# A change to a kernel

A Trainium2 kernel in raw Bass. Each change is traced through the code before it is run; then its result is given, and at the end why.

## The inputs

From the reference program:

~~~python
kernel_name = 'mk_lm_tower_d1_tok_ids768_r4_ff0b1b'
~~~

The reference program's inputs, by name, type and shape:

~~~text
x: int32 [8, 256]
L0_tok_emb: float32 [8000, 192]
L0_tok_Wq: float32 [192, 768]
L0_tok_bq: float32 [768]
L0_tok_Wk: float32 [192, 768]
L0_tok_bk: float32 [768]
L0_tok_Wv: float32 [192, 768]
L0_tok_bv: float32 [768]
L0_tok_Wo: float32 [768, 192]
L0_tok_bo: float32 [192]
L0_tok_W1: float32 [192, 768]
L0_tok_b1: float32 [768]
L0_tok_W2: float32 [768, 192]
L0_tok_b2: float32 [192]
L0_tok_ln1_w: float32 [256, 192]
L0_tok_ln1_b: float32 [256, 192]
L0_tok_ln2_w: float32 [256, 192]
L0_tok_ln2_b: float32 [256, 192]
L0_attn_qkv_w: float32 [576, 192]
L0_attn_qkv_b: float32 [576]
L0_attn_proj_w: float32 [192, 192]
L0_attn_proj_b: float32 [192]
L0_attn_q_norm_w: float32 [16]
L0_attn_k_norm_w: float32 [16]
L0_ffn_gamma_in: float32 [192]
L0_ffn_slots1: float32 [8, 16, 192]
L0_ffn_gamma2: float32 [8, 192]
L0_ffn_w_slot2: float32 [8, 192, 768]
L0_ffn_w1: float32 [8, 4, 192, 1024]
L0_ffn_b1: float32 [8, 4, 1024]
L0_ffn_w2: float32 [8, 4, 512, 192]
L0_ffn_b2: float32 [8, 4, 192]
~~~

## The kernel

This version passes the check below. Parts that the changes do not touch are left out, as marked.

~~~python
from contextlib import ExitStack
import numpy as np
import concourse.bass as bass
from concourse import mybir
ALU = mybir.AluOpType
ACT = mybir.ActivationFunctionType
AX = mybir.AxisListType
F32 = mybir.dt.float32
BF16 = mybir.dt.bfloat16
U32 = mybir.dt.uint32
P = 128
BATCH, SEQ, DIM = 8, 256, 192
HALF = DIM // 2
AUG = HALF + 1
TILES = BATCH * SEQ // P
TPS = SEQ // P
TOK_HID = 768
HC = TOK_HID // P
HEADS, HDIM = 12, 16
QUADS, QH = 3, 4
PARTS = 6
KS = PARTS * HDIM
KM = KS + 2 * QH
SUM = HDIM
GROUP = 64
GPS = SEQ // GROUP
NGROUPS = BATCH * GPS
E1, S1, E2 = 8, 16, 4
MEAN = 4
HID = 512
REST = DIM - P
BUFS = 8
EARLY = 4
ROWS = 4
W = 2
WIDE = 4
STEPS = BATCH // W
ROOT = float(DIM) ** 0.5
# ... lines 39 to 43 left out
ds = bass.ds
# ... lines 45 to 50 left out
class Shared:
    def __init__(self):
        self.t = {}
        self.own, self.before = [], []
# ... lines 55 to 57 left out
        self.before, self.before_scope = self.own, self.own_scope
        self.own, self.own_scope = [], ExitStack()
    def stage_semaphore(self, semaphore):
        s = self.own_scope.enter_context(semaphore)
# ... lines 62 to 66 left out
def fold_weights(nc, g):
    g.next_stage()
    with ExitStack() as ctx:
        sb = lambda name, shape, dt=F32: ctx.enter_context(nc.sbuf_tensor(name, shape, dt))
        sem = lambda name: g.stage_semaphore(nc.semaphore(name))
# ... lines 72 to 74 left out
        w1_t = sb("w1_t", [P, HC, DIM + 1])
        wo = sb("wo", [P, HC, DIM])
        w2 = sb("w2", [P, HC, DIM])
# ... lines 78 to 83 stand in the diff
        slots_rn = sb("slots_rn", [P, 1])
        loaded_qk = sem("loaded_qk")
        loaded_v = sem("loaded_v")
# ... lines 87 to 89 left out
        zeroed = sem("zeroed")
# ... lines 91 to 95 left out
        slots_normed = sem("slots_normed")
# ... lines 97 to 113 left out
        def _(pool):
            pool.dma_start(g.ids[:, :], g.d["ids"]).then_inc(g.ids_loaded, 16)
            nc.gpsimd.memset(g.ident[:, :], 0.0).then_inc(ident_zeroed, 1)
            nc.gpsimd.memset(g.average[:, :], 1.0 / MEAN).then_inc(masks_zeroed, 1)
# ... lines 118 to 141 left out
        def _(act):
# ... lines 143 to 145 left out
            act.dma_start(slots_raw[:, :], g.d["slots1"]).then_inc(loaded_slots, 16)
            nc.scalar.preload_act_table_set(EXP_LN)
            act.wait_ge(loaded_slots, 16)
            nc.scalar.activation(slots_sq[:, :], slots_raw[:, :], ACT.Square,
                                 accum_out=slots_ss[:, :]).then_inc(slots_squared, 1)
# ... lines 151 to 155 left out
            nc.scalar.activation(slots_rn[:, :], slots_ln[:, :], ACT.Exp, scale=-0.5).then_inc(slots_rooted, 1)
        @block.tensor
        def _(pe):
# ... lines 159 to 163 left out
                last.then_inc(folded, 1)
            pe.wait_ge(zeroed, 1)
            pe.wait_ge(row_set, 1)
# ... lines 167 to 177 stand in the diff
                    bank = g.ps[2 + 2 * n + c]
                    for j in range(HC):
                        last = nc.tensor.matmul(bank[0:AUG, 0:DIM], lhs[:, j, c * HALF:c * HALF + AUG],
                                                rhs[:, j, :], start=(j == 0), stop=(c == 0 and j == HC - 1))
                    if c == 1:
                        last = nc.tensor.matmul(bank[0:AUG, 0:DIM], last_row[:, :], tail_bias[:, n, :],
# ... lines 184 to 186 left out
        def _(dve):
# ... lines 188 to 192 left out
            nc.vector.memset(last_row[:, :], 0.0).then_inc(zeroed, 1)
            nc.vector.memset(g.mean_all[:, :], 1.0 / P).then_inc(g.consts_set, 1)
            dve.wait_ge(zeroed, 1)
            nc.vector.memset(last_row[:, HALF:AUG], 1.0).then_inc(row_set, 1)
            for s in range(WIDE):
                nc.vector.memset(g.xt[s][HALF:AUG, :, :], 1.0).then_inc(g.ones_set, 1)
# ... lines 199 to 212 stand in the diff
    with ExitStack() as ctx:
        def sb(name, shape, dt=F32):
            return [ctx.enter_context(nc.sbuf_tensor(f"{name}{s}", shape, dt)) for s in range(WIDE)]
        sem = lambda name: g.stage_semaphore(nc.semaphore(name))
# ... lines 217 to 226 left out
        bn = sb("bn", [P, TPS, 6])
        one = lambda name, shape: ctx.enter_context(nc.sbuf_tensor(name, shape, F32))
# ... lines 229 to 239 left out
        def at(i, s, per=1, n=1):
            return (WIDE * i + s) * per + n
# ... lines 242 to 256 left out
        def _(pool):
# ... lines 258 to 273 left out
            for r in range(2):
                for s in range(2):
                    rows = g.k_t[s][KS:KM, :, :].rearrange("p (q h) n -> p q h n", h=QH)
# ... lines 277 to 292 left out
            def turn(i, ahead):
                for s in range(WIDE):
                    pe.wait_ge(tok["placed"], at(i, s))
                    if ahead:
                        pe.wait_ge(tok["gelued"], WIDE * (i - 1) + s + 1)
                    for c in range(2):
                        for t in range(TPS):
                            last = nc.tensor.transpose(
                                g.ps[2 * s][0:HALF, c * SEQ + t * P:c * SEQ + (t + 1) * P],
                                placed[s][:, t, c * HALF:(c + 1) * HALF], g.ident[:, :])
                    last.then_inc(tok["turned"], 1)
# ... lines 304 to 381 left out
            def root(i, which):
                n = norms(i, which)
                act.wait_ge(tok["var_ready"], n)
                nc.scalar.activation(log_var[:, :], neg_var[:, :], ACT.Ln, bias=g.eps5[:, :], scale=-1.0
                                     ).then_inc(tok["logged"], 1)
                act.wait_ge(tok["logged"], n)
                nc.scalar.activation(rstd[:, :], log_var[:, :], ACT.Exp, scale=-0.5).then_inc(tok["rooted"], 1)
# ... lines 389 to 508 left out
def attention(nc, g):
    g.next_stage()
    QK = 2 * TPS * HEADS
    with ExitStack() as ctx:
        sb = lambda name, shape, dt=F32: ctx.enter_context(nc.sbuf_tensor(name, shape, dt))
        sem = lambda name: g.stage_semaphore(nc.semaphore("att_" + name))
        q_t, k_t, val, ident_b, weight = g.q_t, g.k_t, g.val, g.ident_b, g.qk_weight
        bn = sb("att_bn", [P, TPS, 6])
        mv = sb("att_mv", [P, TPS, 2])
        log_v = sb("att_log", [P, TPS])
# ... lines 519 to 534 left out
        x_t, mixed_t = g.xt[0:2], g.xt[2]
        S = {n: sem(n) for n in (
            "stats", "mean_var", "logged", "rooted", "normed", "x_turned", "x_kept", "qk_made", "v_made",
            "v_kept", "squared", "summed", "rms_logged", "rms_rooted", "scaled", "weighted", "part1",
            "rem1", "part2", "part3", "q_copied", "k_copied", "filled", "fill_kept_v", "fill_kept_s",
            "max_scored", "maxed", "max_hi", "max_rem", "max_lo", "max_turned", "max_kept",
            "scored", "exped", "mixed", "out_kept", "out_turned", "inverted", "divided", "mixed_turned",
# ... lines 542 to 842 left out
        def _(dve):
# ... lines 844 to 941 left out
            def keep_max(n, s, q):
                count = QUADS * n + q
# ... lines 944 to 957 left out
            def add(n):
# ... lines 959 to 963 left out
            def body(n, s, first=False, stat=True, make=True, fill=True):
# ... lines 965 to 1001 left out
        def _(pool):
            def weigh(n):
                for t in range(TPS):
                    pool.wait_ge(S["scaled"], 2 * n + t + 1)
                    q_part = qk[:, 2 * t * HEADS:(2 * t + 1) * HEADS, :]
                    nc.gpsimd.tensor_tensor(q_part, q_part,
                                            weight[:, :].unsqueeze(1).broadcast_to((P, HEADS, HDIM)), ALU.mult
                                            ).then_inc(S["weighted"], 1)
# ... lines 1010 to 1012 left out
            def body(n, s, first=False, stat=True, make=True, fill=True):
                if make:
                    weigh(n + 2)
            schedule(pool, prologue, body, lambda n, s: None)
# ... lines 1017 to 1267 stand in the diff
                load_slot2(sp, g, 0, s)
            for n in range(EARLY):
                load_expert(sp, g, n)
# ... lines 1271 to 1279 stand in the diff
def load_expert(sp, g, n):
    b = n % BUFS
    sp.dma_start(g.w1[b][:, :], g.d["w1"][n // E2, n % E2]).then_inc(g.w1_loaded[b], 16)
    sp.dma_start(g.w2[b][:, :, :], g.d["w2e"][n // E2, n % E2]).then_inc(g.w2_loaded[b], 16)
def second_slots(nc, g):
    g.next_stage()
    with ExitStack() as ctx:
        def sb(name, shape, dt=F32):
            return [ctx.enter_context(nc.sbuf_tensor(f"ss_{name}{s}", shape, dt)) for s in range(W)]
        sem = lambda name: g.stage_semaphore(nc.semaphore("ss_" + name))
        mean_k = sb("mean_k", [HALF, 2, P])
        square = sb("square", [P, DIM])
        ss = sb("ss", [P, E2])
        log_s = sb("log_s", [P, E2])
        factor = sb("factor", [P, E2])
        se = sb("se", [P, E2, DIM])
        weight, loaded = g.w_slot2, g.w_slot2_loaded
        S = {n: [sem(f"{n}{s}") for s in range(W)] for n in (
            "means", "made", "squared", "logged", "rooted", "normed", "turned", "kept_v", "kept_s")}
# ... lines 1299 to 1321 left out
        def _(pe):
# ... lines 1323 to 1332 left out
            def turn(i, s):
                pe.wait_ge(S["normed"][s], i + 1)
                pe.wait_ge(S["kept_v"][s], i)
                pe.wait_ge(S["kept_s"][s], i)
                for c in range(2):
                    for e in range(E2):
                        last = nc.tensor.transpose(g.ps[4 * s + 2 + c][0:HALF, e * P:(e + 1) * P],
                                                   se[s][:, e, c * HALF:(c + 1) * HALF], g.ident[:, :])
                last.then_inc(S["turned"][s], 1)
# ... lines 1342 to 1348 left out
        def _(act):
            def root(i, s):
                act.wait_ge(S["made"][s], i + 1)
                for e in range(E2):
                    act.wait_ge(S["squared"][s], E2 * i + e)
                    nc.scalar.activation(square[s][:, :],
                                         g.ps[4 * s + e // 2][:, (e % 2) * DIM:(e % 2 + 1) * DIM], ACT.Square,
                                         accum_out=ss[s][:, e:e + 1]).then_inc(S["squared"][s], 1)
                act.wait_ge(S["squared"][s], E2 * (i + 1))
                nc.scalar.activation(log_s[s][:, :], ss[s][:, :], ACT.Ln, scale=1.0 / DIM,
                                     bias=g.eps_dim[:, :]).then_inc(S["logged"][s], 1)
                act.wait_ge(S["logged"][s], i + 1)
                nc.scalar.activation(factor[s][:, :], log_s[s][:, :], ACT.Exp, scale=-0.5
                                     ).then_inc(S["rooted"][s], 1)
            def keep(i, s):
                act.wait_ge(S["turned"][s], i + 1)
                nc.scalar.nop(nofuse=True)
                nc.scalar.copy(dest(i, s, 1), source(s, 1)).then_inc(S["kept_s"][s], 1)
# ... lines 1367 to 1376 left out
            def keep(i, s):
                dve.wait_ge(S["turned"][s], i + 1)
                nc.vector.nop(nofuse=True)
                nc.vector.tensor_copy(dest(i, s, 0), source(s, 0)).then_inc(S["kept_v"][s], 1)
# ... lines 1381 to 1387 left out
def second_dispatch(nc, g):
    g.next_stage()
    with ExitStack() as ctx:
        def sb(name, shape, dt=F32):
            return [ctx.enter_context(nc.sbuf_tensor(f"sd_{name}{s}", shape, dt)) for s in range(W)]
        sem = lambda name: g.stage_semaphore(nc.semaphore("sd_" + name))
        yn = sb("yn", [P, GPS, DIM])
        yn_t = [w[:, :, 0:GPS * P] for w in g.w_slot2]
        logits = sb("logits", [P, GPS, P])
# ... lines 1397 to 1402 left out
        comb = sb("comb", [P, GPS, P])
        disp_t = sb("disp_t", [P, GPS, P])
        disp = sb("disp", [P, GPS, P])
        S = {n: sem(n) for n in (
            "yn_turned", "yn_kept_s", "yn_kept_v", "logits_made", "masked", "row_maxed",
            "row_exped", "row_inverted", "combined", "logits_turned", "col_maxed", "col_exped",
            "col_inverted", "dispatched", "disp_turned", "disp_kept", "weights_made", "weights_kept",
            "inputs_kept_s", "inputs_kept_v")}
        fetched = [sem(f"fetched{s}") for s in range(W)]
        inputs_made = [sem(f"inputs_made{s}") for s in range(W)]
        at = lambda i, s, per=1: (W * i + s + 1) * per
# ... lines 1414 to 1568 left out
        def sb(name, shape, dt=F32):
            return [ctx.enter_context(nc.sbuf_tensor(f"ex_{name}{u}", shape, dt)) for u in range(2)]
# ... lines 1571 to 1573 left out
        rows = [ctx.enter_context(nc.sbuf_tensor(f"ex_rows{u}", [P, DIM], F32)) for u in range(ROWS)]
        g.w1 += [ctx.enter_context(nc.sbuf_tensor(f"w1_{b}", [P, 3 * HID], F32)) for b in range(EARLY, BUFS)]
        g.w2 += [ctx.enter_context(nc.sbuf_tensor(f"w2_{b}", [P, HID // P, DIM], F32)) for b in range(EARLY, BUFS)]
        S = {n: sem(n) for n in ("hidden", "gelued", "acted", "made", "kept")}
# ... lines 1578 to 1653 left out
            def keep(n):
                dve.wait_ge(S["made"], n + 1)
                if n >= ROWS:
                    dve.wait_ge(written[n % ROWS], 16 * (n // ROWS))
                nc.vector.tensor_copy(rows[n % ROWS][:, :], out_bank(n)[:, 0:DIM]).then_inc(S["kept"], 1)
# ... lines 1659 to 1667 left out
def combine(nc, g):
    g.next_stage()
    with ExitStack() as ctx:
        def sb(name, shape, dt=F32):
            return [ctx.enter_context(nc.sbuf_tensor(f"co_{name}{s}", shape, dt)) for s in range(WIDE)]
        sem = lambda name: g.stage_semaphore(nc.semaphore("co_" + name))
        rows = sb("rows", [P, GPS, DIM])
        mix = sb("mix", [P, SEQ])
        final = sb("final", [P, TPS, DIM])
        S = {n: sem(n) for n in ("biased_even", "biased_odd", "fetched", "added")}
        mixed = [sem(f"mixed{s}") for s in range(WIDE)]
        stored = [sem(f"stored{s}") for s in range(WIDE)]
        at = lambda i, s: WIDE * i + s + 1
# ... lines 1681 to 1725 left out
        def _(sp):
            g.clear_before(sp)
            with sp.Fori(0, BATCH // WIDE) as i:
                for s in range(WIDE):
                    sp.wait_ge(S["added"], at(i, s))
                    sp.dma_start(g.out[:, ds((WIDE * i + s) * TPS, TPS), :], final[s][:, :, :]
                                 ).then_inc(stored[s], 16)
            for s in range(WIDE):
                sp.wait_ge(stored[s], 16 * BATCH // WIDE)
def tower(nc, d, out):
    g = Shared()
    g.d, g.out = d, out
    with ExitStack() as ctx:
        sb = lambda name, shape, dt=F32: ctx.enter_context(nc.sbuf_tensor(name, shape, dt))
        sem = lambda name: ctx.enter_context(nc.semaphore(name))
        g.psum = ctx.enter_context(nc.psum_tensor("banks", [P, 8, 512], F32))
        g.ps = [g.psum[:, n, :] for n in range(8)]
        g.h = sb("h", [P, TILES, DIM])
        g.ident = sb("ident", [P, P])
        g.average = sb("average", [P, P // MEAN])
# ... lines 1746 to 1752 stand in the diff
        g.w2_loaded = [sem(f"w2_loaded{b}") for b in range(BUFS)]
        g.scratch = nc.dram_tensor("rows_scratch", (E1, E2, P, DIM), F32, kind="Internal").ap()
        g.ids_loaded, g.gathered, g.operands_loaded = sem("ids_loaded"), sem("gathered"), sem("operands_loaded")
        g.ident_made, g.masks_made, g.consts_set = sem("ident_made"), sem("masks_made"), sem("consts_set")
        g.folds_ready, g.ones_set = sem("folds_ready"), sem("ones_set")
        def operands(scope, names):
            for n in names:
                g.t[n] = scope.enter_context(nc.sbuf_tensor(n + "_sb", list(d[n].shape), F32))[
# ... lines 1761 to 1781 left out
        g.yn = sb("yn_all", [P, NGROUPS, DIM])
        g.w_slot2 = [sb(f"w_slot2_{s}", [HALF, 2, E2 * DIM]) for s in range(W)]
        g.w_slot2_loaded = [sem(f"w_slot2_loaded{s}") for s in range(W)]
        g.comb_t = sb("comb_t", [P, BATCH * SEQ])
        g.means_t = sb("means_t", [HALF, 2, E1, NGROUPS, MEAN])
# ... lines 1787 to 1845 left out
~~~

## The check

Each version is built for the chip and then run in the instruction-level simulator with its race detector on. The run must end, and the outputs must be finite and agree with the reference within bounds. A version can fail by a data race, a semaphore race, a deadlock, NaN or inf, wrong values, a read of memory that it has not written, or a refusal by the build. The simulator fills memory that was never written with NaN and refuses most reads of bytes that still belong to an earlier tile.

## Change 1, to the kernel above

~~~diff
--- before.py
+++ after.py
@@ -78,6 +78,7 @@
         tail_bias = sb("tail_bias", [1, 2, DIM])
         last_row = sb("last_row", [1, AUG])
         slots_raw = sb("slots_raw", [P, DIM])
+        slots_two = sb("slots_two", [P, 2 * DIM])
         slots_sq = sb("slots_sq", [P, DIM])
         slots_ss = sb("slots_ss", [P, 1])
         slots_ln = sb("slots_ln", [P, 1])
@@ -167,11 +168,11 @@
             pe.wait_ge(loaded_bias, 16)
             for n, (lhs, rhs, loaded) in enumerate(((wv_t, wo, loaded_v), (w1_t, w2, loaded_1))):
                 if n == 1:
-                    pe.wait_ge(slots_normed, 1)
+                    pe.wait_ge(slots_normed, 2)
                     pe.wait_ge(g.ident_made, 1)
-                    for c in range(2):
-                        last = nc.tensor.transpose(g.ps[6][0:HALF, c * P:(c + 1) * P],
-                                                   slots_raw[:, c * HALF:(c + 1) * HALF], g.ident[:, :])
+                    for c in range(3):
+                        last = nc.tensor.transpose(g.ps[6][:, c * P:(c + 1) * P],
+                                                   slots_two[:, c * P:(c + 1) * P], g.ident[:, :])
                     last.then_inc(slots_turned, 1)
                 pe.wait_ge(loaded, 32)
                 for c in range(2):
@@ -199,14 +200,15 @@
             for n, fold in enumerate((g.qk_fold, g.vo_fold, g.mlp_fold)):
                 if n == 1:
                     dve.wait_ge(slots_rooted, 1)
-                    nc.vector.tensor_scalar(slots_raw[:, :], slots_raw[:, :], slots_rn[:, :], ROOT, ALU.mult,
-                                            ALU.mult).then_inc(slots_normed, 1)
+                    for c in range(2):
+                        nc.vector.tensor_scalar(slots_two[:, c * DIM:(c + 1) * DIM], slots_raw[:, :], slots_rn[:, :],
+                                                ROOT, ALU.mult, ALU.mult).then_inc(slots_normed, 1)
                 for c in range(2):
                     dve.wait_ge(folded, 2 * n + c + 1)
                     nc.vector.tensor_copy(fold[:, c, :], g.ps[2 * n + c][0:AUG, 0:fold.shape[2]]
                                           ).then_inc(g.folds_ready, 1)
             dve.wait_ge(slots_turned, 1)
-            nc.vector.tensor_copy(g.phi_t[:, :, :], g.ps[6][0:HALF, 0:2 * P].rearrange("p (c n) -> p c n", c=2)
+            nc.vector.tensor_copy(g.phi_t[:, :, :], g.ps[6][:, 0:3 * P].rearrange("p (c n) -> p c n", c=3)
                                   ).then_inc(g.folds_ready, 1)
 def token_mixer(nc, g):
     g.next_stage()
@@ -1017,251 +1019,268 @@
 def first_slots(nc, g):
     g.next_stage()
     with ExitStack() as ctx:
-        def sb(name, shape, dt=F32):
-            return [ctx.enter_context(nc.sbuf_tensor(f"fs_{name}{s}", shape, dt)) for s in range(WIDE)]
+        def sb(name, shape, count):
+            return [ctx.enter_context(nc.sbuf_tensor(f"fs_{name}{s}", shape, F32)) for s in range(count)]
         sem = lambda name: g.stage_semaphore(nc.semaphore("fs_" + name))
-        bn = sb("bn", [P, TPS, 6])
         one = lambda name, shape: ctx.enter_context(nc.sbuf_tensor("fs_" + name, shape, F32))
-        mv = one("mv", [P, WIDE * TPS, 2])
-        log_v = one("log_v", [P, WIDE * TPS])
-        factor = one("factor", [P, WIDE * TPS])
-        centred = sb("centred", [P, TPS, DIM])
-        x = sb("x", [P, TPS, DIM])
-        x_t = sb("x_t", [HALF, 2, SEQ])
-        neg_slot = sb("neg_slot", [P, GPS])
-        neg_tok = sb("neg_tok", [P, TPS])
-        disp_t = sb("disp_t", [P, SEQ])
-        disp_sum = sb("disp_sum", [P, GPS])
-        comb = sb("comb", [P, TPS, P])
-        comb_sum = sb("comb_sum", [P, TPS])
-        comb_inv = sb("comb_inv", [P, TPS])
-        disp = sb("disp", [P, GPS, P])
-        square = sb("square", [P, DIM])
-        slot_ss = sb("slot_ss", [P, GPS])
-        eps_part = sb("eps_part", [P, GPS])
-        slot_var = sb("slot_var", [P, GPS])
-        slot_log = sb("slot_log", [P, GPS])
-        slot_fac = sb("slot_fac", [P, GPS])
-        yn = sb("yn", [P, GPS, DIM])
-        mean_rows = sb("mean_rows", [P, DIM])
+        NX, NC = 4, 3
+        bn = one("bn", [P, BATCH, TPS, 6])
+        mv = one("mv", [P, BATCH * TPS, 2])
+        log_v = one("log_v", [P, BATCH * TPS])
+        factor = one("factor", [P, BATCH * TPS])
+        centred = sb("centred", [P, TPS, DIM], 2)
+        x = sb("x", [P, TPS * (DIM + 1)], NX)
+        x_t = sb("x_t", [P, 3, P], 2)
+        neg_slot = one("neg_slot", [P, BATCH, GPS])
+        neg_tok = one("neg_tok", [P, BATCH, TPS])
+        disp_t = sb("disp_t", [P, SEQ], 2)
+        comb = sb("comb", [P, TPS, P], NC)
+        comb_sum = one("comb_sum", [P, BATCH, TPS])
+        comb_inv = one("comb_inv", [P, BATCH, TPS])
+        disp = sb("disp", [P, TPS, P], 2)
+        square = one("square", [P, GPS, DIM])
+        slot_sum = one("slot_sum", [P, BATCH, GPS])
+        slot_ss = one("slot_ss", [P, BATCH, GPS])
+        eps_part = one("eps_part", [P, BATCH, GPS])
+        slot_var = one("slot_var", [P, BATCH, GPS])
+        slot_log = one("slot_log", [P, BATCH, GPS])
+        slot_fac = one("slot_fac", [P, BATCH, GPS])
+        mean_rows = sb("mean_rows", [P, DIM], 2)
         S = {n: sem(n) for n in (
-            "stats", "mean_var", "logged", "rooted", "centred", "weighted", "turned", "kept", "logits",
+            "ones_set", "stats", "mean_var", "logged", "rooted", "centred", "weighted", "turned", "kept", "logits",
             "slot_maxed", "tok_maxed", "disp_exped", "comb_exped", "inverted", "combined", "disp_turned",
-            "comb_turned", "disp_kept", "comb_kept", "slots_made", "squared", "eps_made", "var_made",
-            "slot_logged", "slot_rooted", "slots_normed", "stored", "means_made", "mean_rows_kept",
-            "means_turned", "means_kept", "zeroed")}
-        at = lambda i, s, per=1: (WIDE * i + s + 1) * per
+            "comb_turned", "disp_kept", "comb_kept", "slots_made", "squared", "sums_kept", "eps_made", "var_made",
+            "slot_logged", "slot_rooted", "slots_normed", "means_made", "mean_rows_kept",
+            "means_turned", "means_kept")}
+        MEANS, BY_SLOT, BY_TOKEN, TURN = 0, 1, 2, 3
+        SLOTS = lambda n: (4 + 2 * (n % 2), 5 + 2 * (n % 2))
+        FEATS = lambda t: slice(1 + t * DIM, 1 + (t + 1) * DIM)
+        AND_ONE = lambda t: slice(t * (DIM + 1), (t + 1) * (DIM + 1))
+        def slots_of(n, gr):
+            t = gr // 2
+            first = t * (DIM + 1) + 1 - t
+            return g.ps[SLOTS(n)[gr % 2]][:, first:first + DIM]
+        def chunks(t):
+            return ((slice(0, P), 2 * t), (slice(0, REST) if t == 0 else slice(REST, P), 1))
         block = ctx.enter_context(nc.Block())
         @block.tensor
         def _(pe):
-            pe.wait_ge(S["zeroed"], 2 * WIDE)
-            with pe.Fori(0, BATCH // WIDE) as i:
-                for s in range(WIDE):
-                    pe.wait_ge(S["weighted"], at(i, s))
-                    for c in range(2):
-                        for t in range(TPS):
-                            last = nc.tensor.transpose(
-                                g.ps[2 * s][0:HALF, c * SEQ + t * P:c * SEQ + (t + 1) * P],
-                                x[s][:, t, c * HALF:(c + 1) * HALF], g.ident[:, :])
-                    last.then_inc(S["turned"], 1)
-                for s in range(WIDE):
-                    pe.wait_ge(S["kept"], at(i, s))
-                    bank = g.ps[2 * s + 1]
-                    for c in range(2):
-                        nc.tensor.matmul(bank[:, 0:SEQ], g.phi_t[:, c, :], x_t[s][0:HALF, c, :],
-                                         start=(c == 0), stop=(c == 1))
+            def turn(n):
+                pe.wait_ge(S["weighted"], n + 1)
+                if n >= 2:
+                    pe.wait_ge(S["disp_kept"], n - 1)
+                for c in range(3):
+                    last = nc.tensor.transpose(g.ps[TURN][:, c * P:(c + 1) * P],
+                                               x[n % NX][:, 1 + c * P:1 + (c + 1) * P], g.ident[:, :])
+                last.then_inc(S["turned"], 1)
+            def logits(n):
+                pe.wait_ge(S["kept"], n + 1)
+                pe.wait_ge(S["disp_exped"], GPS * n)
+                pe.wait_ge(S["comb_exped"], TPS * n)
+                for part in range(2):
                     for t in range(TPS):
-                        for c in range(2):
-                            last = nc.tensor.matmul(bank[:, SEQ + t * P:SEQ + (t + 1) * P],
-                                                    x_t[s][0:HALF, c, t * P:(t + 1) * P], g.phi_t[:, c, :],
-                                                    start=(c == 0), stop=(c == 1))
-                    last.then_inc(S["logits"], 1)
-                for s in range(WIDE):
-                    pe.wait_ge(S["disp_exped"], at(i, s, GPS))
-                    for t in range(TPS):
-                        last = nc.tensor.transpose(g.ps[2 * s][:, t * P:(t + 1) * P],
-                                                   disp_t[s][:, t * P:(t + 1) * P], g.ident[:, :])
-                    last.then_inc(S["disp_turned"], 1)
-                for s in range(WIDE):
-                    pe.wait_ge(S["combined"], at(i, s))
-                    for t in range(TPS):
-                        last = nc.tensor.transpose(g.ps[2 * s + 1][:, t * P:(t + 1) * P], comb[s][:, t, :],
-                                                   g.ident[:, :])
-                    last.then_inc(S["comb_turned"], 1)
-                for s in range(WIDE):
-                    pe.wait_ge(S["disp_kept"], at(i, s, 2))
-                    pe.wait_ge(S["comb_kept"], at(i, s))
-                    for gr in range(GPS):
-                        t = gr // 2
-                        last = nc.tensor.matmul(g.ps[2 * s + gr % 2][:, t * DIM:(t + 1) * DIM],
-                                                disp[s][:, gr, :], x[s][:, t, :], start=True, stop=True)
-                    last.then_inc(S["slots_made"], 1)
-                for s in range(WIDE):
-                    pe.wait_ge(S["slots_normed"], at(i, s, GPS))
-                    for gr in range(GPS):
-                        m0 = gr * (P // MEAN)
-                        last = nc.tensor.matmul(g.ps[2 * s + 1][m0:m0 + P // MEAN, 0:DIM], g.average[:, :],
-                                                yn[s][:, gr, :], start=True, stop=True)
-                    last.then_inc(S["means_made"], 1)
-                for s in range(WIDE):
-                    pe.wait_ge(S["mean_rows_kept"], at(i, s))
-                    for c in range(2):
-                        last = nc.tensor.transpose(g.ps[2 * s][0:HALF, c * P:(c + 1) * P],
-                                                   mean_rows[s][:, c * HALF:(c + 1) * HALF], g.ident[:, :])
-                    last.then_inc(S["means_turned"], 1)
+                        for to_slots in (True, False):
+                            of = t if to_slots else 1 - t
+                            rows, c = chunks(of)[part]
+                            of_x, of_phi = x_t[n % 2][rows, c, :], g.phi_t[rows, c, :]
+                            bank, lhs, rhs = (BY_SLOT, of_phi, of_x) if to_slots else (BY_TOKEN, of_x, of_phi)
+                            last = nc.tensor.matmul(g.ps[bank][:, of * P:(of + 1) * P], lhs, rhs,
+                                                    start=(part == 0 and t == 0), stop=(part == 1),
+                                                    skip_group_check=True)
+                last.then_inc(S["logits"], 1)
+            def turn_comb(n):
+                pe.wait_ge(S["combined"], n + 1)
+                pe.wait_ge(S["kept"], min(n + 3, BATCH))
+                for t in range(TPS):
+                    last = nc.tensor.transpose(g.ps[TURN][:, t * P:(t + 1) * P], comb[n % NC][:, t, :], g.ident[:, :])
+                last.then_inc(S["comb_turned"], 1)
+            def turn_disp(n):
+                pe.wait_ge(S["disp_exped"], GPS * (n + 1))
+                pe.wait_ge(S["kept"], min(n + 2, BATCH))
+                pe.wait_ge(S["comb_kept"], n)
+                for t in range(TPS):
+                    last = nc.tensor.transpose(g.ps[TURN][:, t * P:(t + 1) * P],
+                                               disp_t[n % 2][:, t * P:(t + 1) * P], g.ident[:, :])
+                last.then_inc(S["disp_turned"], 1)
+            def make_slots(n):
+                pe.wait_ge(S["disp_kept"], n + 1)
+                pe.wait_ge(S["slots_normed"], GPS * (n - 1) if n else 0)
+                for t in range(TPS):
+                    for half in range(2):
+                        rows = slice(GROUP * half, GROUP * (half + 1))
+                        last = nc.tensor.matmul(g.ps[SLOTS(n)[half]][:, AND_ONE(t)], disp[n % 2][rows, t, :],
+                                                x[n % NX][rows, AND_ONE(t)], start=True, stop=True)
+                last.then_inc(S["slots_made"], 1)
+            def make_means(n):
+                pe.wait_ge(S["slots_normed"], GPS * (n + 1))
+                pe.wait_ge(S["means_kept"], 2 * n)
+                for gr in range(GPS):
+                    m0 = gr * (P // MEAN)
+                    last = nc.tensor.matmul(g.ps[MEANS][m0:m0 + P // MEAN, 0:DIM], g.average[:, :],
+                                            g.yn[:, n * GPS + gr, :], start=True, stop=True)
+                last.then_inc(S["means_made"], 1)
+            def turn_means(n):
+                pe.wait_ge(S["mean_rows_kept"], n + 1)
+                for c in range(2):
+                    last = nc.tensor.transpose(g.ps[MEANS][0:HALF, 2 * P + c * P:2 * P + (c + 1) * P],
+                                               mean_rows[n % 2][:, c * HALF:(c + 1) * HALF], g.ident[:, :])
+                last.then_inc(S["means_turned"], 1)
+            pe.wait_ge(S["ones_set"], 2 * NX)
+            turn(0)
+            for n in range(BATCH + 4):
+                if n < BATCH:
+                    logits(n)
+                if 0 <= n - 2 < BATCH:
+                    turn_comb(n - 2)
+                if 0 <= n - 3 < BATCH:
+                    turn_means(n - 3)
+                if 0 <= n - 1 < BATCH:
+                    turn_disp(n - 1)
+                if n + 1 < BATCH:
+                    turn(n + 1)
+                if 0 <= n - 1 < BATCH:
+                    make_slots(n - 1)
+                if 0 <= n - 2 < BATCH:
+                    make_means(n - 2)
         @block.scalar
         def _(act):
             act.wait_ge(g.consts_set, 2)
-            def root(i):
-                act.wait_ge(S["mean_var"], at(i, WIDE - 1, TPS))
-                nc.scalar.activation(log_v[:, :], mv[:, :, 1], ACT.Ln, scale=1.0 + 1e-6 / DIM,
+            def root(pair):
+                cols = slice(2 * pair * TPS, 2 * (pair + 1) * TPS)
+                act.wait_ge(S["mean_var"], 2 * (pair + 1) * TPS)
+                nc.scalar.activation(log_v[:, cols], mv[:, cols, 1], ACT.Ln, scale=1.0 + 1e-6 / DIM,
                                      bias=g.eps_norms[:, :]).then_inc(S["logged"], 1)
-                act.wait_ge(S["logged"], i + 1)
-                nc.scalar.activation(factor[:, :], log_v[:, :], ACT.Exp, scale=-0.5).then_inc(S["rooted"], 1)
-            def body(i, more):
-                for s in range(WIDE):
-                    act.wait_ge(S["turned"], at(i, s))
-                    nc.scalar.copy(x_t[s][0:HALF, :, :], g.ps[2 * s][0:HALF, :].rearrange("p (c n) -> p c n", c=2)
-                                   ).then_inc(S["kept"], 1)
-                for s in range(WIDE):
-                    act.wait_ge(S["slot_maxed"], at(i, s))
-                    act.wait_ge(S["tok_maxed"], at(i, s))
-                    for gr in range(GPS):
-                        cols = slice(gr * GROUP, (gr + 1) * GROUP)
-                        nc.scalar.activation(disp_t[s][:, cols], g.ps[2 * s + 1][:, cols], ACT.Exp,
-                                             bias=neg_slot[s][:, gr:gr + 1], accum_out=disp_sum[s][:, gr:gr + 1]
-                                             ).then_inc(S["disp_exped"], 1)
-                    for t in range(TPS):
-                        nc.scalar.activation(comb[s][:, t, :], g.ps[2 * s + 1][:, SEQ + t * P:SEQ + (t + 1) * P],
-                                             ACT.Exp, bias=neg_tok[s][:, t:t + 1],
-                                             accum_out=comb_sum[s][:, t:t + 1]).then_inc(S["comb_exped"], 1)
-                if more:
-                    root(i + 1)
-                for s in range(WIDE):
-                    act.wait_ge(S["disp_turned"], at(i, s))
-                    for half in range(2):
-                        rows = slice(GROUP * half, GROUP * (half + 1))
-                        nc.scalar.copy(disp[s][rows, half::2, :],
-                                       g.ps[2 * s][rows, 0:SEQ].rearrange("p (t n) -> p t n", t=TPS)
-                                       ).then_inc(S["disp_kept"], 1)
-                def root_slots(s):
-                    act.wait_ge(S["var_made"], at(i, s))
-                    nc.scalar.activation(slot_log[s][:, :], slot_var[s][:, :], ACT.Ln, scale=1.0 / DIM
-                                         ).then_inc(S["slot_logged"], 1)
-                    act.wait_ge(S["slot_logged"], at(i, s))
-                    nc.scalar.activation(slot_fac[s][:, :], slot_log[s][:, :], ACT.Exp, scale=-0.5
-                                         ).then_inc(S["slot_rooted"], 1)
-                for s in range(WIDE):
-                    act.wait_ge(S["slots_made"], at(i, s))
-                    for gr in range(GPS):
-                        t = gr // 2
-                        act.wait_ge(S["squared"], at(i, s, GPS) - GPS + gr)
-                        nc.scalar.activation(square[s][:, :],
-                                             g.ps[2 * s + gr % 2][:, t * DIM:(t + 1) * DIM], ACT.Square,
-                                             accum_out=slot_ss[s][:, gr:gr + 1]).then_inc(S["squared"], 1)
-                    if s:
-                        root_slots(s - 1)
-                root_slots(WIDE - 1)
-                for s in range(WIDE):
-                    act.wait_ge(S["means_made"], at(i, s))
-                    nc.scalar.copy(mean_rows[s][:, :], g.ps[2 * s + 1][:, 0:DIM]).then_inc(S["mean_rows_kept"], 1)
-                for s in range(WIDE):
-                    nc.scalar.nop(nofuse=True)
-                    nc.scalar.copy(g.yn[:, ds((WIDE * i + s) * GPS, GPS), :], yn[s][:, :, :]
-                                   ).then_inc(S["stored"], 1)
+                act.wait_ge(S["logged"], pair + 1)
+                nc.scalar.activation(factor[:, cols], log_v[:, cols], ACT.Exp, scale=-0.5).then_inc(S["rooted"], 1)
+            def keep(n):
+                act.wait_ge(S["turned"], n + 1)
+                if n >= 2:
+                    act.wait_ge(S["logits"], n - 1)
+                nc.scalar.copy(x_t[n % 2][:, :, :], g.ps[TURN][:, 0:3 * P].rearrange("p (c n) -> p c n", c=3)
+                               ).then_inc(S["kept"], 1)
+            def disp_exp(n):
+                act.wait_ge(S["slot_maxed"], n + 1)
+                if n >= 2:
+                    act.wait_ge(S["disp_turned"], n - 1)
+                for gr in range(GPS):
+                    cols = slice(gr * GROUP, (gr + 1) * GROUP)
+                    nc.scalar.activation(disp_t[n % 2][:, cols], g.ps[BY_SLOT][:, cols], ACT.Exp,
+                                         bias=neg_slot[:, n, gr:gr + 1]).then_inc(S["disp_exped"], 1)
+            def comb_exp(n):
+                act.wait_ge(S["tok_maxed"], n + 1)
+                if n >= NC:
+                    act.wait_ge(S["comb_turned"], n - NC + 1)
+                for t in range(TPS):
+                    nc.scalar.activation(comb[n % NC][:, t, :], g.ps[BY_TOKEN][:, t * P:(t + 1) * P], ACT.Exp,
+                                         bias=neg_tok[:, n, t:t + 1], accum_out=comb_sum[:, n, t:t + 1]
+                                         ).then_inc(S["comb_exped"], 1)
+            def squares(n):
+                act.wait_ge(S["slots_made"], n + 1)
+                act.wait_ge(S["squared"], GPS * n)
+                for gr in range(GPS):
+                    nc.scalar.activation(square[:, gr, :], slots_of(n, gr), ACT.Square,
+                                         accum_out=slot_ss[:, n, gr:gr + 1]).then_inc(S["squared"], 1)
+            def root_slots(n):
+                act.wait_ge(S["var_made"], n + 1)
+                nc.scalar.activation(slot_log[:, n, :], slot_var[:, n, :], ACT.Ln, scale=1.0 / DIM
+                                     ).then_inc(S["slot_logged"], 1)
+                act.wait_ge(S["slot_logged"], n + 1)
+                nc.scalar.activation(slot_fac[:, n, :], slot_log[:, n, :], ACT.Exp, scale=-0.5
+                                     ).then_inc(S["slot_rooted"], 1)
+            def keep_mean_rows(n):
+                act.wait_ge(S["means_made"], n + 1)
+                if n >= 2:
+                    act.wait_ge(S["means_turned"], n - 1)
+                nc.scalar.copy(mean_rows[n % 2][:, :], g.ps[MEANS][:, 0:DIM]).then_inc(S["mean_rows_kept"], 1)
             root(0)
-            with act.Fori(0, BATCH // WIDE - 1) as i:
-                body(i, more=True)
-            body(BATCH // WIDE - 1, more=False)
+            keep(0)
+            root(1)
+            for n in range(BATCH + 4):
+                if 0 <= n - 3 < BATCH:
+                    keep_mean_rows(n - 3)
+                if 0 <= n - 2 < BATCH:
+                    squares(n - 2)
+                    root_slots(n - 2)
+                if n < BATCH:
+                    disp_exp(n)
+                if n + 1 < BATCH:
+                    keep(n + 1)
+                if n < BATCH:
+                    comb_exp(n)
+                if n in (1, 3):
+                    root(2 + n // 2)
         @block.vector
         def _(dve):
-            def row_stats(i):
-                dve.wait_ge(S["rooted"], i)
-                for s in range(WIDE):
-                    for t in range(TPS):
-                        nc.vector.nop(nofuse=True)
-                        row = g.h[:, ds(TPS * (WIDE * i + s) + t, 1), :].rearrange("p a n -> p (a n)")
-                        nc.vector.bn_stats(bn[s][:, t, :], row).then_inc(S["stats"], 1)
-                dve.wait_ge(S["centred"], WIDE * TPS * i)
-                for s in range(WIDE):
-                    dve.wait_ge(S["stats"], at(i, s, TPS))
-                    nc.vector.nop(nofuse=True)
-                    for t in range(TPS):
-                        nc.vector.bn_aggr(mv[:, s * TPS + t, :], bn[s][:, t, :]).then_inc(S["mean_var"], 1)
-            def centre(i):
-                dve.wait_ge(S["rooted"], i + 1)
-                dve.wait_ge(S["weighted"], WIDE * i)
-                for s in range(WIDE):
-                    for t in range(TPS):
-                        row = g.h[:, ds(TPS * (WIDE * i + s) + t, 1), :].rearrange("p a n -> p (a n)")
-                        col = s * TPS + t
-                        nc.vector.tensor_scalar(centred[s][:, t, :], row, mv[:, col, 0:1], factor[:, col:col + 1],
-                                                ALU.subtract, ALU.mult).then_inc(S["centred"], 1)
-            def body(i, more):
-                dve.wait_ge(S["slots_made"], WIDE * i)
-                dve.wait_ge(S["centred"], at(i, WIDE - 1, TPS))
-                for s in range(WIDE):
-                    nc.vector.tensor_tensor(x[s][:, :, :], centred[s][:, :, :],
-                                            g.t["gamma_in"].unsqueeze(1).broadcast_to((P, TPS, DIM)), ALU.mult
-                                            ).then_inc(S["weighted"], 1)
-                for s in range(WIDE):
-                    dve.wait_ge(S["logits"], at(i, s))
-                    nc.vector.tensor_reduce(neg_slot[s][:, :],
-                                            g.ps[2 * s + 1][:, 0:SEQ].rearrange("p (g n) -> p g n", g=GPS),
-                                            AX.X, ALU.max, negate=True).then_inc(S["slot_maxed"], 1)
-                    nc.vector.tensor_reduce(neg_tok[s][:, :],
-                                            g.ps[2 * s + 1][:, SEQ:].rearrange("p (t n) -> p t n", t=TPS),
-                                            AX.X, ALU.max, negate=True).then_inc(S["tok_maxed"], 1)
-                if more:
-                    row_stats(i + 1)
-                for s in range(WIDE):
-                    dve.wait_ge(S["comb_exped"], at(i, s, TPS))
-                    nc.vector.reciprocal(comb_inv[s][:, :], comb_sum[s][:, :]).then_inc(S["inverted"], 1)
-                    dve.wait_ge(S["inverted"], at(i, s))
-                    nc.vector.tensor_tensor(comb[s][:, :, :], comb[s][:, :, :],
-                                            comb_inv[s][:, :].unsqueeze(2).broadcast_to((P, TPS, P)), ALU.mult
-                                            ).then_inc(S["combined"], 1)
-                for s in range(WIDE):
-                    dve.wait_ge(S["comb_turned"], at(i, s))
-                    nc.vector.nop(nofuse=True)
-                    nc.vector.tensor_copy(g.comb_t[:, ds((WIDE * i + s) * SEQ, SEQ)], g.ps[2 * s + 1][:, 0:SEQ]
-                                          ).then_inc(S["comb_kept"], 1)
-                if more:
-                    centre(i + 1)
-                def norm_slots(s):
-                    dve.wait_ge(S["slot_rooted"], at(i, s))
-                    for gr in range(GPS):
-                        t = gr // 2
-                        nc.vector.scalar_tensor_tensor(
-                            out=yn[s][:, gr, :], in0=g.ps[2 * s + gr % 2][:, t * DIM:(t + 1) * DIM],
-                            scalar=slot_fac[s][:, gr:gr + 1], in1=g.t["gamma2"], op0=ALU.mult, op1=ALU.mult
-                            ).then_inc(S["slots_normed"], 1)
-                dve.wait_ge(S["stored"], WIDE * i)
-                for s in range(WIDE):
-                    nc.vector.scalar_tensor_tensor(out=eps_part[s][:, :], in0=disp_sum[s][:, :], scalar=1e-6,
-                                                   in1=disp_sum[s][:, :], op0=ALU.mult, op1=ALU.mult
-                                                   ).then_inc(S["eps_made"], 1)
-                for s in range(WIDE):
-                    dve.wait_ge(S["eps_made"], at(i, s))
-                    dve.wait_ge(S["squared"], at(i, s, GPS))
-                    nc.vector.tensor_tensor(slot_var[s][:, :], slot_ss[s][:, :], eps_part[s][:, :], ALU.add
-                                            ).then_inc(S["var_made"], 1)
-                    if s:
-                        norm_slots(s - 1)
-                norm_slots(WIDE - 1)
-                for s in range(WIDE):
-                    dve.wait_ge(S["means_turned"], at(i, s))
-                    nc.vector.nop(nofuse=True)
-                    for c in range(2):
-                        nc.vector.tensor_copy(
-                            g.means_t[:, c, :, ds((WIDE * i + s) * GPS, GPS), :],
-                            g.ps[2 * s][0:HALF, c * P:(c + 1) * P].rearrange("p (g k m) -> p k g m", g=GPS, k=E1)
-                            ).then_inc(S["means_kept"], 1)
-            row_stats(0)
-            centre(0)
-            with dve.Fori(0, BATCH // WIDE - 1) as i:
-                body(i, more=True)
-            body(BATCH // WIDE - 1, more=False)
+            def row_stats(n):
+                for t in range(TPS):
+                    nc.vector.bn_stats(bn[:, n, t, :], g.h[:, TPS * n + t, :]).then_inc(S["stats"], 1)
+                dve.wait_ge(S["stats"], TPS * (n + 1))
+                for t in range(TPS):
+                    nc.vector.bn_aggr(mv[:, n * TPS + t, :], bn[:, n, t, :]).then_inc(S["mean_var"], 1)
+            def maxima(n):
+                dve.wait_ge(S["logits"], n + 1)
+                nc.vector.tensor_reduce(neg_slot[:, n, :], g.ps[BY_SLOT][:, 0:SEQ].rearrange("p (g n) -> p g n", g=GPS),
+                                        AX.X, ALU.max, negate=True).then_inc(S["slot_maxed"], 1)
+                nc.vector.tensor_reduce(neg_tok[:, n, :], g.ps[BY_TOKEN][:, 0:SEQ].rearrange("p (t n) -> p t n", t=TPS),
+                                        AX.X, ALU.max, negate=True).then_inc(S["tok_maxed"], 1)
+            def invert(n):
+                dve.wait_ge(S["comb_exped"], TPS * (n + 1))
+                nc.vector.reciprocal(comb_inv[:, n, :], comb_sum[:, n, :]).then_inc(S["inverted"], 1)
+            def keep_comb(n):
+                dve.wait_ge(S["comb_turned"], n + 1)
+                nc.vector.tensor_copy(g.comb_t[:, n * SEQ:(n + 1) * SEQ], g.ps[TURN][:, 0:SEQ]
+                                      ).then_inc(S["comb_kept"], 1)
+            def keep_disp(n):
+                dve.wait_ge(S["disp_turned"], n + 1)
+                if n >= 2:
+                    dve.wait_ge(S["slots_made"], n - 1)
+                nc.vector.tensor_copy(disp[n % 2][:, :, :], g.ps[TURN][:, 0:SEQ].rearrange("p (t n) -> p t n", t=TPS)
+                                      ).then_inc(S["disp_kept"], 1)
+            def slot_variance(n):
+                dve.wait_ge(S["squared"], GPS * (n + 1))
+                for t in range(TPS):
+                    col = 0 if t == 0 else 2 * (DIM + 1) - 1
+                    a = SLOTS(n)[0]
+                    nc.vector.tensor_copy(slot_sum[:, n, 2 * t:2 * t + 2], g.psum[:, a:a + 2, col]
+                                          ).then_inc(S["sums_kept"], 1)
+                dve.wait_ge(S["sums_kept"], 2 * (n + 1))
+                nc.vector.scalar_tensor_tensor(out=eps_part[:, n, :], in0=slot_sum[:, n, :], scalar=1e-6,
+                                               in1=slot_sum[:, n, :], op0=ALU.mult, op1=ALU.mult
+                                               ).then_inc(S["eps_made"], 1)
+                dve.wait_ge(S["eps_made"], n + 1)
+                nc.vector.tensor_tensor(slot_var[:, n, :], slot_ss[:, n, :], eps_part[:, n, :], ALU.add
+                                        ).then_inc(S["var_made"], 1)
+            def norm_slots(n):
+                dve.wait_ge(S["slot_rooted"], n + 1)
+                for gr in range(GPS):
+                    nc.vector.scalar_tensor_tensor(
+                        out=g.yn[:, n * GPS + gr, :], in0=slots_of(n, gr), scalar=slot_fac[:, n, gr:gr + 1],
+                        in1=g.t["gamma2"], op0=ALU.mult, op1=ALU.mult).then_inc(S["slots_normed"], 1)
+            def keep_means(n):
+                dve.wait_ge(S["means_turned"], n + 1)
+                for c in range(2):
+                    nc.vector.tensor_copy(
+                        g.means_t[:, c, :, n * GPS:(n + 1) * GPS, :],
+                        g.ps[MEANS][0:HALF, 2 * P + c * P:2 * P + (c + 1) * P].rearrange(
+                            "p (g k m) -> p k g m", g=GPS, k=E1)).then_inc(S["means_kept"], 1)
+            for n in range(4):
+                row_stats(n)
+            for n in range(BATCH + 4):
+                if n < BATCH:
+                    maxima(n)
+                if 0 <= n - 2 < BATCH:
+                    slot_variance(n - 2)
+                    keep_comb(n - 2)
+                if 0 <= n - 1 < BATCH:
+                    keep_disp(n - 1)
+                if 0 <= n - 2 < BATCH:
+                    norm_slots(n - 2)
+                if 0 <= n - 3 < BATCH:
+                    keep_means(n - 3)
+                if n + 4 < BATCH:
+                    row_stats(n + 4)
+                if n < BATCH:
+                    invert(n)
         @block.sync
         def _(sp):
             for s in range(W):
@@ -1271,9 +1290,36 @@
             g.clear_before(sp)
         @block.gpsimd
         def _(pool):
-            for s in range(WIDE):
-                nc.gpsimd.memset(disp[s][0:GROUP, 1::2, :], 0.0).then_inc(S["zeroed"], 1)
-                nc.gpsimd.memset(disp[s][GROUP:P, 0::2, :], 0.0).then_inc(S["zeroed"], 1)
+            def make_x(n):
+                pool.wait_ge(S["rooted"], n // 2 + 1)
+                if n >= 2:
+                    pool.wait_ge(S["weighted"], n - 1)
+                for t in range(TPS):
+                    col = n * TPS + t
+                    nc.gpsimd.tensor_scalar(centred[n % 2][:, t, :], g.h[:, col, :], mv[:, col, 0:1],
+                                            factor[:, col:col + 1], ALU.subtract, ALU.mult
+                                            ).then_inc(S["centred"], 1)
+                pool.wait_ge(S["centred"], TPS * (n + 1))
+                if n >= NX:
+                    pool.wait_ge(S["slots_made"], n - NX + 1)
+                nc.gpsimd.tensor_tensor(x[n % NX][:, 1:1 + TPS * DIM].rearrange("p (t d) -> p t d", t=TPS),
+                                        centred[n % 2][:, :, :],
+                                        g.t["gamma_in"].unsqueeze(1).broadcast_to((P, TPS, DIM)), ALU.mult
+                                        ).then_inc(S["weighted"], 1)
+            def scale_comb(n):
+                pool.wait_ge(S["inverted"], n + 1)
+                nc.gpsimd.tensor_tensor(comb[n % NC][:, :, :], comb[n % NC][:, :, :],
+                                        comb_inv[:, n, :].unsqueeze(2).broadcast_to((P, TPS, P)), ALU.mult
+                                        ).then_inc(S["combined"], 1)
+            for s in range(NX):
+                for col in (0, TPS * (DIM + 1) - 1):
+                    nc.gpsimd.memset(x[s][:, col:col + 1], 1.0).then_inc(S["ones_set"], 1)
+            for n in range(3):
+                make_x(n)
+            for n in range(BATCH):
+                scale_comb(n)
+                if n + 3 < BATCH:
+                    make_x(n + 3)
 def load_slot2(sp, g, i, s):
     sp.dma_start(g.w_slot2[s][:, :, :], g.d["w_slot2"][ds(W * i + s, 1)].rearrange("a p c n -> (a p) c n")
                  ).then_inc(g.w_slot2_loaded[s], 16)
@@ -1746,7 +1792,7 @@
         g.block_mask = sb("block_mask", [P, P])
         g.eps5, g.eps6, g.rms_eps, g.eps_norms, g.eps_dim = (
             sb(name, [P, 1]) for name in ("eps5", "eps6", "rms_eps", "eps_norms", "eps_dim"))
-        g.phi_t = sb("phi_t", [HALF, 2, P])
+        g.phi_t = sb("phi_t", [P, 3, P])
         g.w1 = [sb(f"w1_{b}", [P, 3 * HID]) for b in range(EARLY)]
         g.w2 = [sb(f"w2_{b}", [P, HID // P, DIM]) for b in range(EARLY)]
         g.w1_loaded = [sem(f"w1_loaded{b}") for b in range(BUFS)]
~~~

### Trace

1. The hunks in order.
   - Fold buffers: adds `slots_two` [128, 384], 1536 bytes per partition.
   - Fold PE: `slots_normed` awaited at 2; three full transposes into bank 6, columns 0:384.
   - Fold DVE: two `tensor_scalar` writes into `slots_two`; `phi_t` copied as [128, 3, 128].
   - `first_slots`: PE, ACT, DVE and Pool rewritten with unrolled loops. Banks become 0 (means), 1 (by slot), 2 (by token), 3 (turn) and 4 to 7 (slots). `stored` and `zeroed` go; `ones_set` and `sums_kept` arrive.
   - Pool: gains `make_x`, `scale_comb` and the ones columns.
   - `tower`: `phi_t` grows from 1024 to 1536 bytes.

2. Fold stage. Each of the two `tensor_scalar` instructions increments `slots_normed`, and PE waits for 2. `slots_raw` is only read now. The transposes use 384 of bank 6's 512 columns, while the folds shown use `2 + 2 * n + c`, banks 2 to 5. One increment follows the third transpose, and DVE waits for it. All 128 partitions of `phi_t` are written.

3. Does the feature packing agree? `x` holds a one at column 0, features at 1..384 and a one at 385. Turned chunk 0 is tile 0 features 0..127. Chunk 1 has tile 0 features 128..191 on rows 0:64 and tile 1 features 0..63 on rows 64:128. Chunk 2 is tile 1 features 64..191. `chunks(0)` gives (0:128, c 0) and (0:64, c 1); `chunks(1)` gives (0:128, c 2) and (64:128, c 1). Two adjacent copies of the slots put `phi_t` in the same layout, so each contraction covers all 192 features once.

4. Does `start=(part == 0 and t == 0)` lose a partial sum? In bank 1 the first write is columns 0:128 with start, clearing the bank's bits; columns 128:256 then arrive without start and overwrite. Bank 2 starts with columns 128:256, then 0:128. Part 1 adds to both. The Trainium skill's PSUM page describes exactly this idiom, one first flag per bank with disjoint columns. M is 128, so all quadrants are cleared.

5. Could two row tiles meet in one bank? Part 1 issues (rows 0:64, bank 1), (64:128, bank 2), (64:128, bank 1), (0:64, bank 2). Adjacent members of different row tiles use different banks. The third shares rows with the second, so it follows it; the tensor-engine page has matmuls start and complete in program order. `make_slots` keeps half 0 in `SLOTS(n)[0]` and half 1 in `SLOTS(n)[1]`, so those row tiles never share a bank.

6. Bank 3 has the densest reuse. At trip n PE runs `turn_comb(n-2)`, `turn_disp(n-1)`, `turn(n+1)`.
   - n=0: `turn(1)` has no `disp_kept` wait, but `logits(0)` already waited `kept` 1.
   - n=4: `turn_comb(2)` waits `kept` 5, the read of `turn(4)`; `turn_disp(3)` waits `comb_kept` 3, the read of `turn_comb(2)`; `turn(5)` waits `disp_kept` 4, the read of `turn_disp(3)`.
   - n=8: no `turn(8)` was issued, so `turn_comb(6)` follows `turn_disp(6)` with only `kept` capped at 8. Is `keep_disp(6)` finished? `make_slots(6)`, earlier on PE at n=7, waited `disp_kept` 7. At n=9, `make_slots(7)` plays the same part with 8.

7. Banks 1 and 2. `logits(n)` waits `disp_exped` 4n and `comb_exped` 2n, which cover all four and two exponentials of the previous trip; those follow the maxima. While DVE reduces bank 2, ACT may read bank 1 after `slot_maxed`; the banks differ. `comb_exp` waits `tok_maxed`.

8. Banks 4 to 7. `make_slots(n)` waits `slots_normed` at 4(n-1), meaning norms through n-2 on the same pair; n=0 and n=1 use 0. Squares finish before `slot_variance` reads, since DVE waits `squared` 4(n+1); norms wait `slot_rooted`. Columns: outputs 0:193 and 193:386; `slots_of` starts at 1 and 193; the sums are at 0 and 385. The read `g.psum[:, a:a + 2, col]` is [128, 2], half order matching `gr = 2t + half`. Those sums replace the old `disp_sum`.

9. Bank 0. `make_means(n)` waits `means_kept` 2n, both copies of the previous sequence. `turn_means` waits `mean_rows_kept`, so ACT has left the bank. Columns 256:512 end exactly at the bank.

10. Rotating SBUF buffers.
    - `x`: for n=4 Pool waits `slots_made` 1, releasing slot 0; `turn(0)` precedes that matmul.
    - `centred`: n=2 waits `weighted` 1.
    - `x_t`: `keep(2)` waits `logits` 1.
    - `disp_t`: `disp_exp(2)` waits `disp_turned` 1.
    - `comb`: `comb_exp(3)` waits `comb_turned` 1.
    - `disp`: `keep_disp(2)` waits `slots_made` 1.
    - `mean_rows`: n=2 waits `means_turned` 1.

    The removed zero fill of `disp` went with the zero halves, which are no longer read.

11. Pool operands are all SBUF, `h`, `mv`, `factor`, `centred` and `comb` among them. `rooted` follows `mean_var`, ordering `mv` too. `scale_comb` waits `inverted`, which DVE raises after `comb_exped`. Ones sit outside the written range 1:385, and PE waits `ones_set` 8. No wait for the load of `gamma_in` is printed here before or after; Pool's `rooted` chain passes through DVE, its former reader. The loading lines are left out.

12. Does a cycle of waits exist? At trip n DVE `maxima(n)` needs `logits(n)`, which needs ACT trip n-1. ACT squares need `slots_made` from PE trip n-1; `slot_variance` then releases `root_slots`. PE's `turn_disp(n-1)` needs `keep_comb(n-2)`, after `turn_comb(n-2)` on PE. `keep(n+1)` needs `turn(n+1)`, which needs `keep_disp(n-1)`, ahead of `invert(n)` on DVE. Pool `make_x(n+3)` needs `slots_made` n at PE trip n. `root(2)` at ACT trip 1 needs `mean_var` 12; `row_stats(5)` is at DVE trip 1, ahead of `invert(1)`. `root(3)` at trip 3 gets 16 likewise. At the end, `make_means(7)` at n=9 feeds `keep_mean_rows(7)`, `turn_means(7)` and `keep_means(7)` at n=10. No cycle.

13. Space: `first_slots` shrinks, `yn` alone freeing 12288 bytes. Growth elsewhere is 512 bytes lasting, plus 1536 in the fold; the total cannot be formed. The semaphore list keeps its length.

14. No fault follows from the printed lines. The riskiest new access is `turn_comb(6)` overwriting bank 3 after the last `turn`; it closes with `pe.wait_ge(S["disp_kept"], n + 1)` in `make_slots(6)`. What stays open is builder acceptance of the Pool `tensor_scalar` with two pointer scalars and of `skip_group_check`. The forecast is a pass.

Verdict before the run: it passes the check (chance of passing: 82 in 100).

### Result

The version failed with a data race.

~~~text
PsumBankConflict: PSUM bank conflict (core 0): PE WRITE(banks) and the earlier PE WRITE(banks) both use PSUM bank 1, partitions 0-31, and nothing orders them: the earlier instruction is PE instruction #1525 and engine PE is only synchronized with PE instructions through #1520. PSUM collision: two Tensor Engine matmuls from different row tiles (stationary operands at SBUF partitions 0 and 64, tiling mode 64x128) write the same PSUM bank quadrant (partitions 0-127 and 0-127) without ordering. The PE array runs different row tiles of one tiling mode concurrently; on trn2 this is NRT error 1004 (PSUM_COLLISION) at 4 or more fp32 columns per matmul and silently wrong sums at 1-2 columns.
Prior Instruction I-3664 :  PE Matmult out=[dt.float32@banks_set+512:[[4096, 128], [1, 128]]] in=[dt.float32@fs_x_t0_set+128:[[384, 64], [1, 128]], dt.float32@phi_t_set+128:[[384, 64], [1, 128]]] start_tensor_calc=False stop_tensor_calc=True tile_size=(64, 128) tile_position=(0, 0) 
Current Instruction I-3666 :  PE Matmult out=[dt.float32@banks_set+640:[[4096, 128], [1, 128]]] in=[dt.float32@fs_x_t0_set+24704:[[384, 64], [1, 128]], dt.float32@phi_t_set+24704:[[384, 64], [1, 128]]] start_tensor_calc=False stop_tensor_calc=True tile_size=(64, 128) tile_position=(64, 0) 
~~~

## Trying a fix

The message names two PE matmuls of part 1 in `logits(0)`: both write bank 1, from stationary rows at SBUF partitions 0 and 64, in tiling mode 64x128. PE is synchronized only through #1520, while the earlier matmul is #1525. The change splits chunk 1 by `chunks`, so part 1 issues rows 0:64 to bank 1, 64:128 to bank 2, 64:128 to bank 1, 0:64 to bank 2. Step 5 took queue order through the middle matmul as enough, but different row tiles run concurrently. Bank 2 has the same slip. The repair here makes each bank's second tile wait for completion of its first. Counting both t = 0 matmuls and waiting before t = 1 covers both banks; reordering issue alone supplies no completion wait. `make_slots` keeps its row tiles in separate banks.

~~~diff
--- before.py
+++ after.py
@@ -1052,5 +1052,5 @@
             "comb_turned", "disp_kept", "comb_kept", "slots_made", "squared", "sums_kept", "eps_made", "var_made",
             "slot_logged", "slot_rooted", "slots_normed", "means_made", "mean_rows_kept",
-            "means_turned", "means_kept")}
+            "means_turned", "means_kept", "part1")}
         MEANS, BY_SLOT, BY_TOKEN, TURN = 0, 1, 2, 3
         SLOTS = lambda n: (4 + 2 * (n % 2), 5 + 2 * (n % 2))
@@ -1080,4 +1080,6 @@
                 for part in range(2):
                     for t in range(TPS):
+                        if part == 1 and t == 1:
+                            pe.wait_ge(S["part1"], 2 * (n + 1))
                         for to_slots in (True, False):
                             of = t if to_slots else 1 - t
@@ -1088,4 +1090,6 @@
                                                     start=(part == 0 and t == 0), stop=(part == 1),
                                                     skip_group_check=True)
+                            if part == 1 and t == 0:
+                                last.then_inc(S["part1"], 1)
                 last.then_inc(S["logits"], 1)
             def turn_comb(n):
~~~

Each sequence adds two completion increments, and PE waits for 2(n + 1) before the second pair, so both row-tile pairs in banks 1 and 2 are ordered. The counted matmuls precede the wait, so it cannot deadlock, and later increments follow it. One more stage semaphore is needed against the limit, whose full use is not printed. Later instructions in the rewritten stage were not reached and may hide another fault, but their printed waits recount cleanly. Chance of passing: 82 in 100.

The patched version passed the check.

The pass confirms that the order missing in `logits` was the only fault the check found; the version was not run on a chip. The patch cures the fault in both banks. It costs one semaphore. Its count of two also makes the third matmul await the second, though only the first shares its bank. Giving each row tile its own bank, as `make_slots` does, would need no wait between these matmuls, but it would change which banks ACT and DVE read.

## Why change 1 failed

The rule is on the Trainium skill's PSUM page: different row tiles may not write one PSUM bank at the same time, and software must order them. Disjoint columns do not help. Before the change both contraction chunks read `x_t[s][0:HALF, c, :]` and `g.phi_t[:, c, :]`, which start at partition 0, so every logits matmul used the same row tile. A chip is exposed too: the page measured error 1004 at 4 or more columns, and here there are 128. That exact interleaving was not run on a chip.

The trace in hindsight. Step 5 went wrong. It listed the four part 1 matmuls correctly, but compared only adjacent ones, then took "start and complete in program order" as an order between the first and third. The tensor-engine page also says that matmuls on different row groups run concurrently, with starts about 4 ns apart.

Grouping the step's own list by bank shows two row tiles in each of banks 1 and 2, with no wait between them. The step applied the right test to `make_slots`, where each half keeps its own bank, but not here.

Step 4 holds on the accumulation flags, yet says nothing on this hazard. Step 14 named `turn_comb(6)` as the riskiest access, and its "No fault follows" falls with step 5. The two things it left open, the Pool `tensor_scalar` and `skip_group_check`, are both still in the patched version, which passed.

To carry over. When matmuls use different row tiles, list per PSUM bank and quadrant every row tile that writes it, not just adjacent matmuls, and look for a wait on the earlier one's completion before the other row tile writes; disjoint columns and program order do not supply that order.
